# A change to a kernel

A Trainium2 kernel in raw Bass. Each change is traced through the code before it is run; then its result is given, and at the end why.

## The inputs

From the reference program:

~~~python
kernel_name = 'mk_prb_d1_jaxref_r8_5c19c8'
_drawn_inputs = setup_inputs
def setup_inputs(seed: int=0):
    np.random.seed(seed)
    _w = jnp.asarray
    def _L0_attn_setup():
        import jax, jax.numpy as jnp
        import numpy as np
        D_MODEL = 256
        N_HEADS = 16
        HEAD_DIM = D_MODEL // N_HEADS
        B, T = (2, 256)
        key = jax.random.key(seed)
        ks = jax.random.split(key, 9)
        s = 0.02
        x = jax.random.normal(ks[0], (B, T, D_MODEL), dtype=jnp.float32)
        Wq = jax.random.normal(ks[1], (N_HEADS, D_MODEL, HEAD_DIM), dtype=jnp.float32) * s
        bq = jax.random.normal(ks[2], (N_HEADS, HEAD_DIM), dtype=jnp.float32) * s
        Wk = jax.random.normal(ks[3], (N_HEADS, D_MODEL, HEAD_DIM), dtype=jnp.float32) * s
        bk = jax.random.normal(ks[4], (N_HEADS, HEAD_DIM), dtype=jnp.float32) * s
        Wv = jax.random.normal(ks[5], (N_HEADS, D_MODEL, HEAD_DIM), dtype=jnp.float32) * s
        bv = jax.random.normal(ks[6], (N_HEADS, HEAD_DIM), dtype=jnp.float32) * s
        Wo = jax.random.normal(ks[7], (D_MODEL, D_MODEL), dtype=jnp.float32) * s
        bo = jax.random.normal(ks[8], (D_MODEL,), dtype=jnp.float32) * s
        return {'x': x, 'Wq': Wq, 'bq': bq, 'Wk': Wk, 'bk': bk, 'Wv': Wv, 'bv': bv, 'Wo': Wo, 'bo': bo}
    _L0_attn_in = _L0_attn_setup()
    def _L0_ffn_setup():
        import jax, jax.numpy as jnp
        import numpy as np
        NUM_EXPERTS = 8
        TOP_K = 2
        HIDDEN = 256
        INTER = 256
        SWIGLU_LIMIT = 7.0
        BATCH, SEQ = (4, 256)
        key = jax.random.key(seed)
        k0, k1, k2, k3, k4 = jax.random.split(key, 5)
        x = jax.random.normal(k0, (BATCH, SEQ, HIDDEN), jnp.float32)
        Wr = jax.random.normal(k1, (HIDDEN, NUM_EXPERTS), jnp.float32) * 0.02
        Wg = jax.random.normal(k2, (NUM_EXPERTS, HIDDEN, INTER), jnp.float32) * 0.02
        Wu = jax.random.normal(k3, (NUM_EXPERTS, HIDDEN, INTER), jnp.float32) * 0.02
        Wd = jax.random.normal(k4, (NUM_EXPERTS, INTER, HIDDEN), jnp.float32) * 0.02
        return {'hidden_states': x, 'Wr': Wr, 'Wg': Wg, 'Wu': Wu, 'Wd': Wd}
    _L0_ffn_in = _L0_ffn_setup()
    _d = {'L0_attn_x': _L0_attn_in['x'], 'L0_attn_Wq': _L0_attn_in['Wq'], 'L0_attn_bq': _L0_attn_in['bq'], 'L0_attn_Wk': _L0_attn_in['Wk'], 'L0_attn_bk': _L0_attn_in['bk'], 'L0_attn_Wv': _L0_attn_in['Wv'], 'L0_attn_bv': _L0_attn_in['bv'], 'L0_attn_Wo': _L0_attn_in['Wo'], 'L0_attn_bo': _L0_attn_in['bo'], 'L0_ffn_Wr': _L0_ffn_in['Wr'], 'L0_ffn_Wg': _L0_ffn_in['Wg'], 'L0_ffn_Wu': _L0_ffn_in['Wu'], 'L0_ffn_Wd': _L0_ffn_in['Wd']}
    _x0 = _d['L0_attn_x']
    _d['L0_attn_x'] = jax.random.normal(jax.random.fold_in(jax.random.key(seed), 1), (2, 1024, 256), dtype=_x0.dtype)
    del _x0
    return _d
def setup_inputs(seed=0):
    import zlib
    import numpy as np
    out = dict(_drawn_inputs(seed))
    spreads = {}
    factors = {'L0_attn_Wq': 8.0,
     'L0_attn_bq': 8.0,
     'L0_attn_Wk': 8.0,
     'L0_attn_bk': 64.0,
     'L0_attn_Wv': 6.421,
     'L0_attn_bv': 8.0,
     'L0_attn_Wo': 5.035,
     'L0_attn_bo': 9.348,
     'L0_ffn_Wr': 5.46,
     'L0_ffn_Wg': 4.738,
     'L0_ffn_Wu': 4.684,
     'L0_ffn_Wd': 4.687}
    for name, (base, spread) in spreads.items():
        noise = np.random.default_rng([zlib.crc32(name.encode()), seed]).standard_normal(out[name].shape)
        drawn = base * np.exp(spread * noise) if base else spread * noise
        out[name] = jnp.asarray(drawn.astype(out[name].dtype))
    for name, factor in factors.items():
        out[name] = (out[name] * factor).astype(out[name].dtype)
    return out
~~~

## The kernel

This version passes the check below. Parts that the changes do not touch are left out, as marked.

~~~python
from contextlib import ExitStack
import concourse.bass as bass
import numpy as np
from concourse import mybir
F32 = mybir.dt.float32
BF16 = mybir.dt.bfloat16
I32 = mybir.dt.int32
U32 = mybir.dt.uint32
ALU = mybir.AluOpType
ACT = mybir.ActivationFunctionType
AX = mybir.AxisListType
P = 128
B, T, D = 2, 1024, 256
H, HD = 16, 16
E, F = 8, 256
N = B * T
NT = N // P
TB = T // P
DC = D // P
EPS = 1e-5
SCALE = HD ** -0.5
LIMIT = 7.0
NEG = -3.0e38
BANK = 512
UH = 4
G = H // UH
UNITS = B * G
PARTS = 3
Q_PARTS = (0, 1, 2, 0, 1, 0)
K_PARTS = (0, 0, 0, 1, 1, 2)
MAXROW = HD * len(Q_PARTS)
KROWS = MAXROW + PARTS
SLOTS = 3
VW = HD + 1
VROW = H * VW + 32 - VW
STEPS = [(c, j) for c in range(T // BANK) for j in range((c + 1) * BANK // P)]
NS = len(STEPS)
CHUNKS = [(h, i, s) for h in range(UH) for i in range(TB) for s in range(i * P // BANK + 1)]
NCH = len(CHUNKS)
CH_PER_STEP = 5
QKS = B * 2 * (H * HD // P) * (T // BANK)
MAX_TILES = 2 * N // P + E - 1
PAD = 4 * N
CONSTS = 6
EXPERTS_FROM, EXPERTS_TO = 21, 74
def step_span(n):
    c, j = STEPS[n]
    t0 = max(P * j, BANK * c)
    return t0, BANK * (c + 1) - t0
def diagonal(n):
    c, j = STEPS[n]
    return P * j >= BANK * c
DIAG = [sum(diagonal(m) for m in range(n)) for n in range(NS + 1)]
def qk_tile(k):
    return k // 8, k // 4 % 2, k // 2 % 2, k % 2
def make_plan():
    plan = [("ln", 0), ("ln", 1)] + [("xnt", q, c) for q in range(2) for c in range(DC)]
    for k in range(4):
        plan += [("qk", k), ("qk_lo", k)]
    plan += [("store", 0), ("store", 1), ("load", 0), ("ln", 2), ("ln", 3)]
    fill = [[("qk", 4), ("qk_lo", 4)], [("v", 0)], [("v", 1)], [("qk", 5), ("qk_lo", 5), ("store", 2)], [("v", 2)], [("v", 3)],
            [("qk", 6), ("qk_lo", 6)], [("v", 4)], [("v", 5)], [("qk", 7), ("qk_lo", 7), ("store", 3), ("load", 1)],
            [("v", 6)], [("v", 7)], [("xnt", 2, 0)], [("xnt", 2, 1)], [("xnt", 3, 0)], [("xnt", 3, 1)]]
    fill += [[("v", t)] for t in range(TB, NT)] + [[("top",)]]
    m = 0
    for f, items in enumerate(fill):
        plan += items
        upto = max(0, (f - 5)) * NCH // (len(fill) - 6)
        plan += [("nat", 0, i) for i in range(m, upto)]
        m = max(m, upto)
    plan += [("negate", 0), ("load", 2), ("neg", 0), ("route",), ("place",)]
    beside = {g: [[], [], [], [], []] for g in range(NS * UNITS + 1)}
    for k in range(8):
        beside[k][0] += [("qk", 8 + k)]
        beside[k][1] += [("qk_lo", 8 + k)]
        if k % 2:
            beside[k][2] += [("store", 4 + k // 2)]
        beside[k][3] += [("wgu", k)]
        beside[k + 9][3] += [("wd", k)]
    for i in range(NT):
        beside[3 + i * 2 // 3][4] += [("list", i)]
    beside[14][4] += [("list_load",)]
    beside[17][4] += [("token",)]
    beside[18][4] += [("gather", 0), ("gather", 1)]
    project_at = [G * NS + 1 + t // 2 for t in range(TB)]
    free = [g for g in range(EXPERTS_FROM, EXPERTS_TO) if g not in project_at[2:]]
    steps = [free[i * len(free) // MAX_TILES] for i in range(MAX_TILES)]
    beside[steps[0] - 1][4] += [("moe_x", 0)]
    for i, g in enumerate(steps):
        beside[g][0] += [("moe_gu", i)]
        beside[g][1] += [("moe_hid", i)]
        beside[g][2] += [("moe_h", i)]
        if i + 1 < MAX_TILES:
            beside[g][3] += [("moe_x", i + 1)]
        if i + 2 < MAX_TILES:
            beside[g][4] += [("gather", i + 2)]
        beside[g][4] += [("moe_y", i), ("scatter", i)]
    for t, g in enumerate(project_at):
        q = (2 if t < 2 else 0) + t % 2
        beside[g][q] += [("proj_t", t)]
        beside[g][q + 1] += [("proj", t)]
    z_from = EXPERTS_TO + 2
    for t in range(NT):
        beside[z_from + t][1] += [("z_load", t)]
        beside[z_from + t + 3][2] += [("sum", t)]
        if t < TB:
            beside[z_from + t + 3][3] += [("out", t)]
    for g in range(NS * UNITS):
        u, n = divmod(g, NS)
        chunks = [("nat", u + 1, m) for m in range(CH_PER_STEP * n, min(CH_PER_STEP * (n + 1), NCH))]
        if u + 1 == UNITS:
            chunks = []
        half = (u, 0) if n == 5 else (u - 1, 1) if n == 1 and u else None
        for q in range(UH + 1):
            plan += [("s", g, q)] if q < UH else [("pv", g - 1)] if g else []
            plan += chunks[q:q + 1]
            if chunks[q:q + 1] and chunks[q][2] == NCH - 1:
                plan += [("negate", u + 1)]
            if q == 1 and half:
                plan += [("norm", *half)]
            plan += beside[g][q]
            if q == 0 and n == NS - 2 and u + 1 < UNITS:
                plan += [("neg", u + 1)]
            if q == 0 and n == 0 and u and u + 2 < UNITS:
                plan += [("load", u + 2)]
            if g and n in (4, 0) and q == UH:
                plan += [("y_copy", (g - 1) // NS, 0 if n == 4 else 1)]
            if q == 0 and half:
                plan += [("y_t", *half)]
    last = UNITS - 1
    plan += [("pv", NS * UNITS - 1), ("y_copy", last, 1), ("y_t", last, 1), ("norm", last, 1)]
    plan += [("proj_t", TB)]
# ... lines 133 to 135 left out
PLAN = make_plan()
def bank_of(stage):
    kind = stage[0]
    if kind in ("xnt",):
        return stage[2] % 2
    if kind in ("qk", "v"):
        return stage[1] % 2
    if kind in ("route", "neg", "y_t", "moe_x", "moe_h", "moe_y", "proj_t"):
        return 0
    if kind in ("moe_gu", "proj"):
        return 1
    return None
FILLS = [[st for st in PLAN if bank_of(st) == bank] for bank in range(2)]
FILL_AT = {st: (bank, n) for bank in range(2) for n, st in enumerate(FILLS[bank])}
def build(nc, x_d, wqk_d, wvr_d, bqk_d, bv_d, wo_d, bo_d, wgu_d, wd_d, out_d):
    with ExitStack() as ctx:
        def sb(name, shape, dt=F32):
            return ctx.enter_context(nc.sbuf_tensor(name, shape, dt))
        def sem(name):
            return ctx.enter_context(nc.semaphore(name))
        xn_d = nc.dram_tensor("xn_rows", [N, D], F32).ap()
        qk_d = nc.dram_tensor("qk_parts", [2, PARTS, H, HD, N], BF16).ap()
        slot_d = nc.dram_tensor("slot_values", [MAX_TILES * P, 1], I32).ap()
        z_d = nc.dram_tensor("expert_rows", [2 * N, D], F32).ap()
        x = sb("x", [P, NT, D])
        xnt_moe = sb("xnt", [P, DC, N])
        wqk = sb("wqk", [P, 2, DC, H * HD])
# ... lines 163 to 172 left out
        stage = sb("stage", [P, 2, PARTS, T], BF16)
        resid = sb("resid", [P, 2, BANK])
        v = sb("v", [P, NT, VROW])
        packq = sb("packq", [P, SLOTS, UH, T], BF16)
        packk = sb("packk", [P, SLOTS, UH, T], BF16)
# ... lines 178 to 192 left out
        ones = sb("ones", [P, P], BF16)
# ... lines 194 to 199 left out
        top = sb("top", [P, NT, E])
# ... lines 201 to 212 left out
        place = sb("place", [P, NT, E])
# ... lines 214 to 224 left out
        token = sb("token", [P, MAX_TILES], I32)
        wgu = sb("wgu", [P, E * DC * 2 * F])
        wd = xnt_moe[:, :, :].rearrange("p c n -> p (c n)")
        xg = sb("xg", [P, 2, D])
        xgt = sb("xgt", [P, 2, DC, P])
# ... lines 230 to 235 left out
        ps_s = ctx.enter_context(nc.psum_tensor("ps_s", [P, 3, BANK], F32))
        ps_m = ctx.enter_context(nc.psum_tensor("ps_m", [P, 2, BANK], F32))
        ps_y = ctx.enter_context(nc.psum_tensor("ps_y", [P, BANK], F32))
        ps_w = ctx.enter_context(nc.psum_tensor("ps_w", [P, 2, BANK], F32))
        filled = [sem(f"filled{i}") for i in range(2)]
# ... lines 241 to 246 left out
        wd_in = sem("wd_in")
        consts = sem("consts")
        const_step = sem("const_step")
        ln_step = sem("ln_step")
        var_ready = sem("var_ready")
        rstd_ready = sem("rstd_ready")
        xn_ready = sem("xn_ready")
# ... lines 254 to 257 left out
        qk_lo = sem("qk_lo")
# ... lines 259 to 291 left out
        def wait_room(pe, stage):
            bank, n = FILL_AT[stage]
            if n:
                pe.wait_ge(freed[bank], n)
            return bank, filled[bank]
        def wait_filled(eng, stage):
            bank, n = FILL_AT[stage]
            eng.wait_ge(filled[bank], n + 1)
            return bank
        def wait_freed(eng, stage):
            bank, n = FILL_AT[stage]
            eng.wait_ge(freed[bank], n + 1)
        def walk(stages):
            for kind, *args in PLAN:
                if kind in stages:
                    stages[kind](*args)
        PACKS = 2 * len(Q_PARTS)
        def span_rows(q):
            return slice(4 * q, 4 * q + 4)
# ... lines 311 to 313 left out
            def store(w):
                b, grp, op, _ = qk_tile(2 * w)
                sp.wait_ge(qk_hi, 2 * w + 2)
                sp.wait_ge(qk_mid, 2 * w + 2)
                sp.wait_ge(qk_lo, 2 * w + 2)
                for part in range(PARTS):
                    dst = qk_d[op, part, 8 * grp:8 * grp + 8, :, T * b:T * b + T].rearrange("h d t -> (h d) t")
                    sp.dma_start(dst, stage[:, w % 2, part, :]).then_inc(qk_out[w % 2], 16)
# ... lines 322 to 333 left out
            def neg_rows(u):
                wait_freed(sp, ("neg", u))
                for part in range(PARTS):
                    dst = packq[MAXROW + part:MAXROW + part + 1, u % SLOTS, :, :]
                    sp.dma_start(dst.rearrange("o h (i t) -> o (h i) t", t=P),
                                 negt[32 * part:32 * part + 32, :]).then_inc(neg_in[u % SLOTS], 16)
            def load_wgu(e):
                w = E * DC * 2 * F // 8
                sp.dma_start(wgu[:, w * e:w * (e + 1)], wgu_d[:, w * e:w * (e + 1)]).then_inc(wgu_in, 16)
            def load_wd(e):
                w = E * DC * D // 8
                if e == 0:
                    for k in range(QKS - 2, QKS):
                        wait_freed(sp, ("qk", k))
                    for t in range(NT - 2, NT):
                        wait_freed(sp, ("v", t))
                sp.dma_start(wd[:, w * e:w * (e + 1)], wd_d[:, w * e:w * (e + 1)]).then_inc(wd_in, 16)
            def load_list():
                sp.wait_ge(list_out, 16 * 2 * NT)
                sp.dma_start(slots[:, :], slot_d.rearrange("(p i) o -> p (i o)", p=P)).then_inc(list_in, 16)
            def load_z(t):
                if t == 0:
                    for s in range(2):
                        sp.wait_ge(scatter_out[s], 16 * len(range(s, MAX_TILES, 2)))
                    for s in qk_out:
                        sp.wait_ge(s, 16 * PARTS * QKS // 4)
                if t >= 2:
                    sp.wait_ge(summed, t - 1)
                sp.dma_start(z[:, t % 2, :, :],
                             z_d[2 * P * t:2 * P * (t + 1), :].rearrange("(p k) d -> p k d", k=2)).then_inc(z_in[t % 2], 16)
            def store_out(t):
                if t < TB:
                    sp.wait_ge(summed, t + 1)
                else:
                    wait_freed(sp, ("proj", t))
                sp.dma_start(out_d[P * t:P * (t + 1), :], x[:, t, :]).then_inc(out_done, 16)
            def store_xn(q):
                sp.wait_ge(xn_ready, 4 * (q + 1))
                sp.dma_start(xn_d[P * 4 * q:P * 4 * (q + 1), :].rearrange("(t p) d -> p t d", p=P),
                             xn[:, span_rows(q), :]).then_inc(xn_out, 16)
# ... lines 374 to 382 left out
        def _(pool):
            steps = [0]
            def chain(ins):
                ins.then_inc(const_step, 1)
                steps[0] += 1
                pool.wait_ge(const_step, steps[0])
            def inverse_deviation(q):
                pool.wait_ge(var_ready, q + 1)
                pool.tensor_tensor(rstd[:, span_rows(q)], vareps[:, span_rows(q)], neghalf[:, :], ALU.pow)\
                    .then_inc(rstd_ready, 1)
# ... lines 393 to 395 left out
            chain(pool.affine_select(out=ident[:, :], in_=ident[:, :], compare_op=ALU.not_equal, fill=1.0, base=0,
                                     pattern=[[-1, P]], channel_multiplier=1))
            pool.tensor_copy(identb[:, :], ident[:, :]).then_inc(consts, 1)
            inverse_deviation(0)
            chain(pool.memset(maskrow[:, :], 0.0))
            pool.affine_select(out=maskrow[:, BANK - P:], in_=maskrow[:, BANK - P:], compare_op=ALU.is_ge, fill=NEG,
                               base=0, pattern=[[-1, P]], channel_multiplier=1).then_inc(consts, 1)
            inverse_deviation(1)
            chain(pool.memset(lower[:, :], 0.0))
            pool.affine_select(out=lower[:, :], in_=lower[:, :], compare_op=ALU.is_ge, fill=1.0, base=0,
                               pattern=[[-1, P]], channel_multiplier=1).then_inc(consts, 1)
            inverse_deviation(2)
            pool.memset(one8[:, :], 1.0)
# ... lines 409 to 412 left out
            pool.iota(iota_t[:, :], pattern=[[1, MAX_TILES]], base=0, channel_multiplier=0,
                      allow_small_or_imprecise_dtypes=True)
            pool.iota(slot_val[:, :, :], pattern=[[2 * P, NT], [1, 2]], base=0, channel_multiplier=2).then_inc(consts, 1)
            chain(pool.memset(v[:, :, :], 1.0))
            chain(pool.memset(packq[MAXROW:KROWS, :, :, :], 0.0))
            chain(pool.memset(packk[MAXROW:KROWS, :, :, :], 1.0))
            pool.memset(ones[:, :], 1.0).then_inc(consts, 1)
            def place_tokens(i):
                if i == 0:
                    pool.wait_ge(pos_ready, 1)
                    pool.wait_ge(list_init, 16)
                for k in range(2):
                    pool.indirect_dma_start(out=slot_d, out_offset=bass.IndirectOffsetOnAxis(ap=pos[:, k, i:i + 1], axis=0),
                                            in_=slot_val[:, i, k:k + 1], in_offset=None).then_inc(list_out, 16)
            def gather(i):
                if i == 0:
                    pool.wait_ge(token_ready, 1)
                    pool.wait_ge(xn_out, 16 * 4)
                if i >= 2:
                    wait_filled(pool, ("moe_x", i - 2))
                pool.indirect_dma_start(out=xg[:, i % 2, :], out_offset=None, in_=xn_d,
                                        in_offset=bass.IndirectOffsetOnAxis(ap=token[:, i:i + 1], axis=0))\
                    .then_inc(gather_in[i % 2], 16)
            def scatter(i):
                wait_freed(pool, ("moe_y", i))
                pool.indirect_dma_start(out=z_d, out_offset=bass.IndirectOffsetOnAxis(ap=slots[:, i:i + 1], axis=0),
                                        in_=yo[:, i % 2, :], in_offset=None, bounds_check=2 * N - 1, oob_is_err=False)\
                    .then_inc(scatter_out[i % 2], 16)
            def mask(g, h):
                u, n = divmod(g, NS)
                if h == UH - 1 and diagonal(n):
                    pool.wait_ge(probs_ready, UH * (g + 1))
                    cols = probs[:, g % 2, :, 0:P]
                    pool.affine_select(out=cols, in_=cols, compare_op=ALU.is_ge, fill=0.0, base=0,
                                       pattern=[[0, UH], [1, P]], channel_multiplier=-1).then_inc(probs_masked, 1)
            def zero_rows(u):
                if u >= SLOTS:
                    pool.wait_ge(scores_ready, UH * NS * (u - SLOTS + 1))
                    pool.wait_ge(probs_masked, DIAG[NS] * (u - 2))
                    pool.memset(packq[MAXROW:KROWS, u % SLOTS, :, :], 0.0).then_inc(maxrow_zero, 1)
                    pool.wait_ge(maxrow_zero, u - SLOTS + 1)
# ... lines 454 to 456 left out
            def copy_xnt(q, c):
                bank = wait_filled(act, ("xnt", q, c))
                act.copy(xnt_moe[:, c, 4 * P * q:4 * P * (q + 1)], ps_w[:, bank, :]).then_inc(freed[bank], 1)
            def qk_hi_part(k):
                _, grp, op, n = qk_tile(k)
                w = k // 2
                if k == 0:
                    act.wait_ge(wqk_in, 32)
                bank = wait_filled(act, ("qk", k))
                if w >= 2:
                    act.wait_ge(qk_out[w % 2], 16 * PARTS * (w // 2))
                act.activation(stage[:, w % 2, 0, BANK * n:BANK * (n + 1)], ps_w[:, bank, :], ACT.Identity,
                               bias=bqk[:, op, grp:grp + 1], scale=1.0).then_inc(qk_hi, 1)
            def qk_mid_part(k):
                wait_freed(act, ("qk", k))
                act.copy(stage[:, k // 2 % 2, 1, BANK * (k % 2):BANK * (k % 2 + 1)], resid[:, k % 2, :]).then_inc(qk_mid, 1)
            def gates():
                act.wait_ge(gate_logit, 1)
                act.activation(eg[:, :], dl[:, :], ACT.Exp).then_inc(gate_exp, 1)
            def exps(g, h):
                _, width = step_span(g % NS)
                k = UH * g + h
                act.wait_ge(scores_ready, k + 1)
                if g == 0 and h == 0:
                    act.wait_ge(xn_out, 16 * 4)
                if g >= 2 and h == 0:
                    act.wait_ge(pv_done, g - 1)
                act.activation(probs[:, g % 2, h, 0:width], ps_s[:, k % 3, 0:width], ACT.Exp, scale=SCALE)\
                   .then_inc(probs_ready, 1)
            def copy_y(u, c):
                act.wait_ge(pv_done, NS * u + (4 if c == 0 else NS))
                if 2 * u + c:
                    wait_filled(act, ("y_t", *divmod(2 * u + c - 1, 2)))
                act.copy(yraw[:, :], ps_y[:, :]).then_inc(y_raw, 1)
            def copy_yt(t):
                bank = wait_filled(act, ("proj_t", t))
                if t >= 2:
                    wait_filled(act, ("proj", t - 2))
                act.copy(yt[:, t % 2, :, :], ps_w[:, bank, 0:D].rearrange("p (a t) -> p a t", a=DC)).then_inc(freed[bank], 1)
            def copy_xgt(i):
                bank = wait_filled(act, ("moe_x", i))
                if i >= 2:
                    wait_filled(act, ("moe_gu", i - 2))
                act.copy(xgt[:, i % 2, :, :], ps_w[:, bank, 0:D].rearrange("p (c t) -> p c t", c=DC)).then_inc(freed[bank], 1)
            def silu_gate(i):
                bank = wait_filled(act, ("moe_gu", i))
                if i >= 2:
                    wait_freed(act, ("moe_gu", i - 2))
                act.activation(tanh[:, i % 2, :], ps_w[:, bank, 0:F], ACT.Tanh, scale=0.5).then_inc(tanh_ready, 1)
            def copy_hidt(i):
                bank = wait_filled(act, ("moe_h", i))
                if i >= 2:
                    wait_filled(act, ("moe_y", i - 2))
                act.copy(hidt[:, i % 2, :, :], ps_w[:, bank, 0:F].rearrange("p (c t) -> p c t", c=DC)).then_inc(freed[bank], 1)
            def copy_yo(i):
                bank = wait_filled(act, ("moe_y", i))
                if i >= 2:
                    act.wait_ge(scatter_out[i % 2], 16 * (i // 2))
                act.mul(yo[:, i % 2, :], ps_w[:, bank, 0:D], 0.5).then_inc(freed[bank], 1)
# ... lines 516 to 524 left out
        def _(dve):
            count = {}
            def chain(s, ins):
                ins.then_inc(s, 1)
                count[s.name] = count.get(s.name, 0) + 1
                dve.wait_ge(s, count[s.name])
# ... lines 531 to 543 left out
            def qk_resid_part(k):
                _, grp, op, n = qk_tile(k)
                bank, _ = FILL_AT[("qk", k)]
                dve.wait_ge(qk_hi, k + 1)
                if k >= 2:
                    dve.wait_ge(qk_lo, k - 1)
                dve.scalar_tensor_tensor(resid[:, k % 2, :], ps_w[:, bank, :], bqk[:, op, grp:grp + 1],
                                         stage[:, k // 2 % 2, 0, BANK * n:BANK * (n + 1)], ALU.add, ALU.subtract)\
                   .then_inc(freed[bank], 1)
            def qk_lo_part(k):
                w, n = divmod(k, 2)
                cols = slice(BANK * n, BANK * (n + 1))
                dve.wait_ge(qk_mid, k + 1)
                dve.tensor_tensor(stage[:, w % 2, 2, cols], resid[:, k % 2, :], stage[:, w % 2, 1, cols],
                                  ALU.subtract).then_inc(qk_lo, 1)
            def add_v_bias(t):
                if t == 0:
                    dve.wait_ge(wvr_in, 32)
                    dve.wait_ge(consts, CONSTS)
                bank = wait_filled(dve, ("v", t))
                dst = v[:, t, 0:H * VW].rearrange("p (h w) -> p h w", w=VW)[:, :, 0:HD]
                dve.tensor_tensor(dst, ps_w[:, bank, 0:H * HD].rearrange("p (h w) -> p h w", w=HD),
                                  bv[:, :].rearrange("p (h w) -> p h w", w=HD), ALU.add).then_inc(v_ready, 1)
                dve.tensor_copy(lg[:, t, :], ps_w[:, bank, H * HD:H * HD + E]).then_inc(freed[bank], 1)
            def row_max(u, m):
                h, i, s = CHUNKS[m]
                n = NCH * u + m
                width = min(P * (i + 1) - BANK * s, BANK)
                into = mxa[:, u % 2, h, i:i + 1] if s == 0 else mxb[:, u % 2, h, i - TB // 2:i - TB // 2 + 1]
                dve.wait_ge(nat_ready, n + 1)
                if s == i * P // BANK:
                    ins = dve.tensor_tensor_reduce(out=ps_m[:, n % 2, 0:width], in0=ps_m[:, n % 2, 0:width],
                                                   in1=maskrow[:, BANK - width:], scale=1.0, scalar=NEG,
# ... lines 577 to 580 left out
            def negate_max(u):
                dve.wait_ge(max_done, NCH * (u + 1))
                m = mxa[:, u % 2, :, :]
                chain(neg_step, dve.tensor_tensor(m[:, :, TB // 2:], m[:, :, TB // 2:], mxb[:, u % 2, :, :], ALU.max))
                if u:
                    wait_filled(dve, ("neg", u - 1))
                chain(neg_step, dve.tensor_scalar(negm[:, 0, :, :], m, -1.0, None, ALU.mult))
                chain(neg_step, dve.scalar_tensor_tensor(negr[:, :, :], m, -1.0, negm[:, 0, :, :], ALU.mult, ALU.subtract))
                chain(neg_step, dve.tensor_copy(negm[:, 1, :, :], negr[:, :, :]))
                dve.tensor_tensor(negm[:, 2, :, :], negr[:, :, :], negm[:, 1, :, :], ALU.subtract).then_inc(neg_cols, 1)
            def copy_neg(u):
                bank = wait_filled(dve, ("neg", u))
                if u:
                    dve.wait_ge(neg_in[(u - 1) % SLOTS], 16 * PARTS * ((u - 1) // SLOTS + 1))
                dve.tensor_copy(negt[0:96, :], ps_w[0:96, bank, 0:P // 2].bitcast(BF16)).then_inc(freed[bank], 1)
            def normalise(u, c):
                bank = wait_filled(dve, ("y_t", u, c))
                part = ps_w[:, bank, :].rearrange("p (t h w) -> p t h w", t=4, h=UH)
                chain(rec_ready, dve.reciprocal(rec[:, :, :], part[:, :, :, HD]))
                g = u % G
                if u == G and c == 0:
                    wait_filled(dve, ("proj_t", TB - 1))
                dst = y[:, 4 * c:4 * c + 4, UH * HD * g:UH * HD * (g + 1)].rearrange("p t (h w) -> p t h w", h=UH)
                dve.tensor_tensor(dst, part[:, :, :, 0:HD], rec[:, :, :].unsqueeze(3).to_broadcast([P, 4, UH, HD]),
                                  ALU.mult).then_inc(freed[bank], 1)
            def add_experts(t):
                dve.wait_ge(z_in[t % 2], 16 * (t // 2 + 1))
                if t < TB:
                    wait_freed(dve, ("proj", t))
                chain(sum_step, dve.scalar_tensor_tensor(x[:, t, :], z[:, t % 2, 0, :], gate[:, t, 0:1], x[:, t, :],
                                                         ALU.mult, ALU.add))
                dve.scalar_tensor_tensor(x[:, t, :], z[:, t % 2, 1, :], gate[:, t, 1:2], x[:, t, :],
                                         ALU.mult, ALU.add).then_inc(summed, 1)
            def add_projection(t):
                bank = wait_filled(dve, ("proj", t))
                if t >= TB:
                    dve.wait_ge(summed, t + 1)
                dve.tensor_tensor(x[:, t, :], ps_w[:, bank, 0:D], x[:, t, :], ALU.add).then_inc(freed[bank], 1)
# ... lines 619 to 667 left out
            def token_of_slot():
                dve.wait_ge(list_in, 16)
                chain(route_step, dve.tensor_scalar(clip[:, :], slots[:, :], float(2 * N - 1), None, ALU.min))
                dve.tensor_scalar(token[:, :], clip[:, :], 1, None, ALU.logical_shift_right).then_inc(token_ready, 1)
            def hidden(i):
                bank, _ = FILL_AT[("moe_gu", i)]
                dve.wait_ge(tanh_ready, i + 1)
                if i >= 2:
                    wait_filled(dve, ("moe_h", i - 2))
                chain(hid_step, dve.scalar_tensor_tensor(tanh[:, i % 2, :], tanh[:, i % 2, :], 1.0, ps_w[:, bank, 0:F],
                                                         ALU.add, ALU.mult))
                dve.scalar_tensor_tensor(hid[:, i % 2, :], tanh[:, i % 2, :], 2 * LIMIT, ps_w[:, bank, F:2 * F],
                                         ALU.min, ALU.mult).then_inc(freed[bank], 1)
            walk({"ln": layernorm, "qk": qk_resid_part, "qk_lo": qk_lo_part, "v": add_v_bias, "nat": row_max,
                  "negate": negate_max, "neg": copy_neg, "norm": normalise, "sum": add_experts, "proj": add_projection,
                  "top": best_two, "place": place_slots, "token": token_of_slot, "moe_hid": hidden})
        @block.tensor
        def _(pe):
            expert = {}
            def transpose_xn(q, c):
                if q == 0 and c == 0:
                    pe.wait_ge(consts, 2)
                bank, full = wait_room(pe, ("xnt", q, c))
                pe.wait_ge(xn_ready, 4 * q + 4)
                for t in range(4):
                    ins = pe.transpose(ps_w[:, bank, P * t:P * (t + 1)], xn[:, 4 * q + t, P * c:P * (c + 1)], ident[:, :])
                ins.then_inc(full, 1)
            def project_qk(k):
                b, grp, op, n = qk_tile(k)
                if k % 8 == 0:
                    pe.wait_ge(wqk_in, 32)
                    for c in range(DC):
                        wait_freed(pe, ("xnt", 2 * b + 1, c))
                bank, full = wait_room(pe, ("qk", k))
                cols = slice(T * b + BANK * n, T * b + BANK * (n + 1))
                for c in range(DC):
                    ins = pe.matmul(ps_w[:, bank, :], wqk[:, op, c, P * grp:P * (grp + 1)], xnt_moe[:, c, cols],
                                    start=c == 0, stop=c == DC - 1)
                ins.then_inc(full, 1)
            def project_v(t):
                if t == 0:
                    pe.wait_ge(wvr_in, 32)
                if t == TB:
                    for c in range(DC):
                        wait_freed(pe, ("xnt", 3, c))
                bank, full = wait_room(pe, ("v", t))
                for c in range(DC):
                    ins = pe.matmul(ps_w[:, bank, 0:H * HD + E], xnt_moe[:, c, P * t:P * (t + 1)], wvr[:, c, :],
                                    start=c == 0, stop=c == DC - 1)
                ins.then_inc(full, 1)
            def route():
                pe.wait_ge(hots_ready, 1)
                bank, full = wait_room(pe, ("route",))
                pe.matmul(ps_w[:, bank, 0:P], lower[:, :], hots[:, :, :], start=True, stop=False, skip_group_check=True)
                for t in range(NT - 1):
# ... lines 723 to 726 left out
                for t in range(NT):
                    ins = pe.matmul(ps_w[:, bank, P:P + E], ones[:, :], hots[:, t, :], start=False, stop=t == NT - 1,
                                    skip_group_check=True)
                ins.then_inc(full, 1)
            def natural(u, m):
                h, i, s = CHUNKS[m]
                n = NCH * u + m
                width = min(P * (i + 1) - BANK * s, BANK)
                if m == 0:
                    pe.wait_ge(consts, CONSTS)
                    pe.wait_ge(pack_in[u % SLOTS], 16 * PACKS * (u // SLOTS + 1))
                    if u >= SLOTS:
                        pe.wait_ge(maxrow_zero, u - SLOTS + 1)
# ... lines 740 to 744 left out
            def transpose_neg(u):
                pe.wait_ge(neg_cols, u + 1)
                bank, full = wait_room(pe, ("neg", u))
                pe.transpose(ps_w[0:96, bank, 0:P // 2].bitcast(BF16), negm[:, :, :, :].rearrange("p a h i -> p (a h i)"),
                             identb[:, :]).then_inc(full, 1)
            def scores(g, h):
                u, n = divmod(g, NS)
                t0, width = step_span(n)
                j = STEPS[n][1]
                k = UH * g + h
                if n == 0 and h == 0:
                    pe.wait_ge(neg_in[u % SLOTS], 16 * PARTS * (u // SLOTS + 1))
                if k >= 3:
                    pe.wait_ge(probs_ready, k - 2)
                pe.matmul(ps_s[:, k % 3, 0:width], packk[0:KROWS, u % SLOTS, h, P * j:P * (j + 1)],
                          packq[0:KROWS, u % SLOTS, h, t0:t0 + width], start=True, stop=True).then_inc(scores_ready, 1)
# ... lines 761 to 778 left out
            def transpose_y(u, c):
                pe.wait_ge(y_raw, 2 * u + c + 1)
                bank, full = wait_room(pe, ("y_t", u, c))
                for t in range(4):
                    ins = pe.transpose(ps_w[:, bank, P * t:P * (t + 1)], yraw[:, P * t:P * (t + 1)], ident[:, :])
                ins.then_inc(full, 1)
            def transpose_heads(t):
                if t % TB == 0:
                    wait_freed(pe, ("y_t", G * (t // TB) + G - 1, 1))
                bank, full = wait_room(pe, ("proj_t", t))
                for c in range(DC):
                    ins = pe.transpose(ps_w[:, bank, P * c:P * (c + 1)], y[:, t % TB, P * c:P * (c + 1)], ident[:, :])
                ins.then_inc(full, 1)
            def project(t):
                if t == 0:
                    pe.wait_ge(wo_in, 32)
                wait_freed(pe, ("proj_t", t))
                bank, full = wait_room(pe, ("proj", t))
                for c in range(DC):
                    ins = pe.matmul(ps_w[:, bank, 0:D], yt[:, t % 2, c, :], wo[:, c, :], start=c == 0, stop=c == DC - 1)
                ins.then_inc(full, 1)
            def transpose_rows(i):
                pe.wait_ge(gather_in[i % 2], 16 * (i // 2 + 1))
                bank, full = wait_room(pe, ("moe_x", i))
                for c in range(DC):
                    ins = pe.transpose(ps_w[:, bank, P * c:P * (c + 1)], xg[:, i % 2, P * c:P * (c + 1)], ident[:, :])
                ins.then_inc(full, 1)
            def gate_up(i):
                if i == 0:
                    pe.wait_ge(eid_ready, 1)
                    pe.wait_ge(wgu_in, 16 * 8)
                    pe.wait_ge(wd_in, 16 * 8)
                expert[i] = pe.value_load(eid[0:1, i:i + 1], min_val=0, max_val=E - 1)
                wait_freed(pe, ("moe_x", i))
                bank, full = wait_room(pe, ("moe_gu", i))
                for c in range(DC):
                    ins = pe.matmul(ps_w[:, bank, :], xgt[:, i % 2, c, :],
                                    wgu[:, bass.ds(expert[i] * (DC * 2 * F) + c * 2 * F, 2 * F)],
                                    start=c == 0, stop=c == DC - 1)
                ins.then_inc(full, 1)
            def transpose_hidden(i):
                wait_freed(pe, ("moe_gu", i))
                bank, full = wait_room(pe, ("moe_h", i))
                for c in range(DC):
                    ins = pe.transpose(ps_w[:, bank, P * c:P * (c + 1)], hid[:, i % 2, P * c:P * (c + 1)], ident[:, :])
                ins.then_inc(full, 1)
            def down(i):
                wait_freed(pe, ("moe_h", i))
                bank, full = wait_room(pe, ("moe_y", i))
                for c in range(DC):
                    ins = pe.matmul(ps_w[:, bank, 0:D], hidt[:, i % 2, c, :],
                                    wd[:, bass.ds(expert[i] * (DC * D) + c * D, D)], start=c == 0, stop=c == DC - 1)
                ins.then_inc(full, 1)
            walk({"xnt": transpose_xn, "qk": project_qk, "v": project_v, "route": route, "nat": natural,
                  "neg": transpose_neg, "s": scores, "pv": weigh_v, "y_t": transpose_y, "proj_t": transpose_heads,
                  "proj": project, "moe_x": transpose_rows, "moe_gu": gate_up, "moe_h": transpose_hidden,
                  "moe_y": down})
_SHAPES = {
    "x": (N, D), "wqk": (P, 2, DC, H * HD), "wvr": (P, DC, H * HD + E), "bqk": (P, 2, 2), "bv": (H * HD,),
    "wo": (P, DC, D), "bo": (D,), "wgu": (P, E * DC * 2 * F), "wd": (P, E * DC * D),
}
def kernel(**inputs):
# ... lines 841 to 843 left out
    def chunked(w):
        return w.reshape(-1, P, w.shape[-1]).transpose(1, 0, 2)
    def heads(w):
        return w.transpose(1, 0, 2).reshape(D, H * HD)
    def experts(w):
        return np.stack([chunked(m) for m in w], axis=1).reshape(P, -1)
# ... lines 850 to 862 left out
    args = {k: nc.dram_tensor(f"in_{k}", _SHAPES[k], F32, kind="ExternalInput").ap() for k in _SHAPES}
    out = nc.dram_tensor("out", (N, D), F32, kind="ExternalOutput").ap()
# ... lines 865 to 869 left out
~~~

## The check

Each version is built for the chip and then run in the instruction-level simulator with its race detector on. The run must end, and the outputs must be finite and agree with the reference within bounds. A version can fail by a data race, a semaphore race, a deadlock, NaN or inf, wrong values, a read of memory that it has not written, or a refusal by the build. The simulator fills memory that was never written with NaN and refuses most reads of bytes that still belong to an earlier tile.

## Change 1, to the kernel above

~~~diff
--- before.py
+++ after.py
@@ -37,12 +37,14 @@
 NS = len(STEPS)
 CHUNKS = [(h, i, s) for h in range(UH) for i in range(TB) for s in range(i * P // BANK + 1)]
 NCH = len(CHUNKS)
-CH_PER_STEP = 5
+SPS = UH + 1
 QKS = B * 2 * (H * HD // P) * (T // BANK)
 MAX_TILES = 2 * N // P + E - 1
 PAD = 4 * N
 CONSTS = 6
-EXPERTS_FROM, EXPERTS_TO = 21, 74
+LIST_FROM, LIST_TO = 3 * SPS, 12 * SPS
+EXPERTS_FROM, EXPERTS_TO = 17 * SPS, 86 * SPS
+SUM_FROM = EXPERTS_TO + 8
 def step_span(n):
     c, j = STEPS[n]
     t0 = max(P * j, BANK * c)
@@ -55,78 +57,88 @@
     return k // 8, k // 4 % 2, k // 2 % 2, k % 2
 def make_plan():
     plan = [("ln", 0), ("ln", 1)] + [("xnt", q, c) for q in range(2) for c in range(DC)]
+    def qk(k):
+        return [("qk_first", k), ("qk", k), ("qk_lo", k)]
     for k in range(4):
-        plan += [("qk", k), ("qk_lo", k)]
-    plan += [("store", 0), ("store", 1), ("load", 0), ("ln", 2), ("ln", 3)]
-    fill = [[("qk", 4), ("qk_lo", 4)], [("v", 0)], [("v", 1)], [("qk", 5), ("qk_lo", 5), ("store", 2)], [("v", 2)], [("v", 3)],
-            [("qk", 6), ("qk_lo", 6)], [("v", 4)], [("v", 5)], [("qk", 7), ("qk_lo", 7), ("store", 3), ("load", 1)],
-            [("v", 6)], [("v", 7)], [("xnt", 2, 0)], [("xnt", 2, 1)], [("xnt", 3, 0)], [("xnt", 3, 1)]]
-    fill += [[("v", t)] for t in range(TB, NT)] + [[("top",)]]
-    m = 0
-    for f, items in enumerate(fill):
-        plan += items
-        upto = max(0, (f - 5)) * NCH // (len(fill) - 6)
-        plan += [("nat", 0, i) for i in range(m, upto)]
-        m = max(m, upto)
-    plan += [("negate", 0), ("load", 2), ("neg", 0), ("route",), ("place",)]
-    beside = {g: [[], [], [], [], []] for g in range(NS * UNITS + 1)}
+        plan += qk(k)
+    plan += [("store", 0), ("store", 1), ("load", 0), ("ln", 2)] + qk(4) + qk(5)
+    plan += [("store", 2), ("ln", 3), ("v", 0), ("v", 1)] + qk(6) + qk(7) + [("store", 3), ("load", 1)]
+    plan += [("xnt", q, c) for q in range(2, 4) for c in range(DC)] + [("v", 2), ("v", 3)]
+    side = [("v", t) for t in range(4, NT)]
+    for m in range(NCH):
+        plan += [("nat", 0, m)]
+        if m % 3 == 2 and side:
+            plan += [side.pop(0)]
+    plan += side + [("negate", 0), ("neg", 0), ("load", 2), ("top",)]
+    last_slot = NS * UNITS * SPS
+    beside = [[] for _ in range(last_slot)]
+    def at(slot, *stages):
+        beside[min(slot, last_slot - 1)].extend(stages)
+    at(1, ("route",))
+    at(2, ("place",))
     for k in range(8):
-        beside[k][0] += [("qk", 8 + k)]
-        beside[k][1] += [("qk_lo", 8 + k)]
+        s = SPS * (k + 1) + 1
+        at(s, ("qk_first", 8 + k))
+        at(s + 1, ("qk", 8 + k))
+        at(s + 2, ("qk_lo", 8 + k))
         if k % 2:
-            beside[k][2] += [("store", 4 + k // 2)]
-        beside[k][3] += [("wgu", k)]
-        beside[k + 9][3] += [("wd", k)]
+            at(s + 3, ("store", 4 + k // 2))
+    for k in range(8):
+        at(SPS * (k + 9), ("wgu", k))
+        at(SPS * (k + 9) + 3, ("wd", k))
     for i in range(NT):
-        beside[3 + i * 2 // 3][4] += [("list", i)]
-    beside[14][4] += [("list_load",)]
-    beside[17][4] += [("token",)]
-    beside[18][4] += [("gather", 0), ("gather", 1)]
-    project_at = [G * NS + 1 + t // 2 for t in range(TB)]
-    free = [g for g in range(EXPERTS_FROM, EXPERTS_TO) if g not in project_at[2:]]
-    steps = [free[i * len(free) // MAX_TILES] for i in range(MAX_TILES)]
-    beside[steps[0] - 1][4] += [("moe_x", 0)]
-    for i, g in enumerate(steps):
-        beside[g][0] += [("moe_gu", i)]
-        beside[g][1] += [("moe_hid", i)]
-        beside[g][2] += [("moe_h", i)]
-        if i + 1 < MAX_TILES:
-            beside[g][3] += [("moe_x", i + 1)]
+        at(LIST_FROM + i * (LIST_TO - LIST_FROM) // NT, ("list", i))
+    at(LIST_TO + 2, ("list_load",))
+    at(LIST_TO + 14, ("token",))
+    at(LIST_TO + 15, ("gather", 0), ("gather", 1))
+    project_from = SPS * (G * NS + 1) + 2
+    for t in range(TB):
+        at(project_from + 2 * t, ("proj_t", t))
+        at(project_from + 2 * t + 1, ("proj", t))
+    free = [s for s in range(EXPERTS_FROM, EXPERTS_TO) if not project_from - 3 < s < project_from + 2 * TB]
+    for i in range(MAX_TILES):
+        s = free[i * len(free) // MAX_TILES]
+        at(s, ("moe_x", i))
         if i + 2 < MAX_TILES:
-            beside[g][4] += [("gather", i + 2)]
-        beside[g][4] += [("moe_y", i), ("scatter", i)]
-    for t, g in enumerate(project_at):
-        q = (2 if t < 2 else 0) + t % 2
-        beside[g][q] += [("proj_t", t)]
-        beside[g][q + 1] += [("proj", t)]
-    z_from = EXPERTS_TO + 2
+            at(s, ("gather", i + 2))
+        at(s + 1, ("moe_gu_first", i))
+        at(s + 2, ("moe_gu", i))
+        at(s + 3, ("moe_hid", i))
+        at(s + 4, ("moe_h", i))
+        at(s + 6, ("moe_y", i), ("scatter", i))
     for t in range(NT):
-        beside[z_from + t][1] += [("z_load", t)]
-        beside[z_from + t + 3][2] += [("sum", t)]
+        at(SUM_FROM + t * (last_slot - SUM_FROM - 12) // NT, ("z_load", t))
+        at(SUM_FROM + t * (last_slot - SUM_FROM - 12) // NT + 9, ("sum", t))
         if t < TB:
-            beside[z_from + t + 3][3] += [("out", t)]
+            at(SUM_FROM + t * (last_slot - SUM_FROM - 12) // NT + 9, ("out", t))
+    naturals = [("nat", u, m) for u in range(1, UNITS) for m in range(NCH)]
+    lead = NS - 2
+    chunk_at = [i * lead * SPS // NCH if i < NCH else SPS * (lead + (i - NCH) // 4) + (i - NCH) % 4
+                for i in range(len(naturals))]
+    chunks = [[] for _ in range(last_slot)]
+    for s, stage in zip(chunk_at, naturals):
+        chunks[s].append(stage)
     for g in range(NS * UNITS):
         u, n = divmod(g, NS)
-        chunks = [("nat", u + 1, m) for m in range(CH_PER_STEP * n, min(CH_PER_STEP * (n + 1), NCH))]
-        if u + 1 == UNITS:
-            chunks = []
         half = (u, 0) if n == 5 else (u - 1, 1) if n == 1 and u else None
-        for q in range(UH + 1):
+        for q in range(SPS):
+            slot = SPS * g + q
             plan += [("s", g, q)] if q < UH else [("pv", g - 1)] if g else []
-            plan += chunks[q:q + 1]
-            if chunks[q:q + 1] and chunks[q][2] == NCH - 1:
-                plan += [("negate", u + 1)]
+            plan += chunks[slot]
+            for _, unit, m in chunks[slot]:
+                if m == NCH - 1:
+                    plan += [("negate", unit)]
             if q == 1 and half:
                 plan += [("norm", *half)]
-            plan += beside[g][q]
+            if q == 0 and half:
+                plan += [("y_t", *half)]
+            plan += beside[slot]
             if q == 0 and n == NS - 2 and u + 1 < UNITS:
                 plan += [("neg", u + 1)]
             if q == 0 and n == 0 and u and u + 2 < UNITS:
                 plan += [("load", u + 2)]
             if g and n in (4, 0) and q == UH:
                 plan += [("y_copy", (g - 1) // NS, 0 if n == 4 else 1)]
-            if q == 0 and half:
-                plan += [("y_t", *half)]
     last = UNITS - 1
     plan += [("pv", NS * UNITS - 1), ("y_copy", last, 1), ("y_t", last, 1), ("norm", last, 1)]
     plan += [("proj_t", TB)]
@@ -247,6 +259,7 @@
         wd_in = sem("wd_in")
         consts = sem("consts")
         const_step = sem("const_step")
+        first_rows = sem("first_rows")
         ln_step = sem("ln_step")
         var_ready = sem("var_ready")
         rstd_ready = sem("rstd_ready")
@@ -413,10 +426,9 @@
             pool.iota(iota_t[:, :], pattern=[[1, MAX_TILES]], base=0, channel_multiplier=0,
                       allow_small_or_imprecise_dtypes=True)
             pool.iota(slot_val[:, :, :], pattern=[[2 * P, NT], [1, 2]], base=0, channel_multiplier=2).then_inc(consts, 1)
-            chain(pool.memset(v[:, :, :], 1.0))
-            chain(pool.memset(packq[MAXROW:KROWS, :, :, :], 0.0))
-            chain(pool.memset(packk[MAXROW:KROWS, :, :, :], 1.0))
-            pool.memset(ones[:, :], 1.0).then_inc(consts, 1)
+            chain(pool.memset(ones[:, :], 1.0))
+            chain(pool.memset(packq[MAXROW:KROWS, 1:, :, :], 0.0))
+            pool.memset(packk[MAXROW:KROWS, 1:, :, :], 1.0).then_inc(consts, 1)
             def place_tokens(i):
                 if i == 0:
                     pool.wait_ge(pos_ready, 1)
@@ -559,7 +571,6 @@
             def add_v_bias(t):
                 if t == 0:
                     dve.wait_ge(wvr_in, 32)
-                    dve.wait_ge(consts, CONSTS)
                 bank = wait_filled(dve, ("v", t))
                 dst = v[:, t, 0:H * VW].rearrange("p (h w) -> p h w", w=VW)[:, :, 0:HD]
                 dve.tensor_tensor(dst, ps_w[:, bank, 0:H * HD].rearrange("p (h w) -> p h w", w=HD),
@@ -570,6 +581,8 @@
                 n = NCH * u + m
                 width = min(P * (i + 1) - BANK * s, BANK)
                 into = mxa[:, u % 2, h, i:i + 1] if s == 0 else mxb[:, u % 2, h, i - TB // 2:i - TB // 2 + 1]
+                if n == 0:
+                    dve.wait_ge(consts, 3)
                 dve.wait_ge(nat_ready, n + 1)
                 if s == i * P // BANK:
                     ins = dve.tensor_tensor_reduce(out=ps_m[:, n % 2, 0:width], in0=ps_m[:, n % 2, 0:width],
@@ -678,6 +691,10 @@
                                                          ALU.add, ALU.mult))
                 dve.scalar_tensor_tensor(hid[:, i % 2, :], tanh[:, i % 2, :], 2 * LIMIT, ps_w[:, bank, F:2 * F],
                                          ALU.min, ALU.mult).then_inc(freed[bank], 1)
+            dve.memset(v[:, :, 0:H * VW].rearrange("p t (h w) -> p t h w", w=VW)[:, :, :, HD:VW], 1.0)
+            dve.memset(v[:, :, H * VW:VROW], 1.0)
+            dve.memset(packq[MAXROW:KROWS, 0, :, :], 0.0)
+            dve.memset(packk[MAXROW:KROWS, 0, :, :], 1.0).then_inc(first_rows, 1)
             walk({"ln": layernorm, "qk": qk_resid_part, "qk_lo": qk_lo_part, "v": add_v_bias, "nat": row_max,
                   "negate": negate_max, "neg": copy_neg, "norm": normalise, "sum": add_experts, "proj": add_projection,
                   "top": best_two, "place": place_slots, "token": token_of_slot, "moe_hid": hidden})
@@ -692,18 +709,22 @@
                 for t in range(4):
                     ins = pe.transpose(ps_w[:, bank, P * t:P * (t + 1)], xn[:, 4 * q + t, P * c:P * (c + 1)], ident[:, :])
                 ins.then_inc(full, 1)
-            def project_qk(k):
+            def qk_product(k, c):
                 b, grp, op, n = qk_tile(k)
+                bank, _ = FILL_AT[("qk", k)]
+                cols = slice(T * b + BANK * n, T * b + BANK * (n + 1))
+                return pe.matmul(ps_w[:, bank, :], wqk[:, op, c, P * grp:P * (grp + 1)], xnt_moe[:, c, cols],
+                                 start=c == 0, stop=c == DC - 1)
+            def project_qk_first(k):
+                b = qk_tile(k)[0]
                 if k % 8 == 0:
                     pe.wait_ge(wqk_in, 32)
                     for c in range(DC):
                         wait_freed(pe, ("xnt", 2 * b + 1, c))
-                bank, full = wait_room(pe, ("qk", k))
-                cols = slice(T * b + BANK * n, T * b + BANK * (n + 1))
-                for c in range(DC):
-                    ins = pe.matmul(ps_w[:, bank, :], wqk[:, op, c, P * grp:P * (grp + 1)], xnt_moe[:, c, cols],
-                                    start=c == 0, stop=c == DC - 1)
-                ins.then_inc(full, 1)
+                wait_room(pe, ("qk", k))
+                qk_product(k, 0)
+            def project_qk(k):
+                qk_product(k, 1).then_inc(filled[FILL_AT[("qk", k)][0]], 1)
             def project_v(t):
                 if t == 0:
                     pe.wait_ge(wvr_in, 32)
@@ -733,7 +754,10 @@
                 n = NCH * u + m
                 width = min(P * (i + 1) - BANK * s, BANK)
                 if m == 0:
-                    pe.wait_ge(consts, CONSTS)
+                    if u == 0:
+                        pe.wait_ge(first_rows, 1)
+                    elif u == 1:
+                        pe.wait_ge(consts, CONSTS)
                     pe.wait_ge(pack_in[u % SLOTS], 16 * PACKS * (u // SLOTS + 1))
                     if u >= SLOTS:
                         pe.wait_ge(maxrow_zero, u - SLOTS + 1)
@@ -803,19 +827,22 @@
                 for c in range(DC):
                     ins = pe.transpose(ps_w[:, bank, P * c:P * (c + 1)], xg[:, i % 2, P * c:P * (c + 1)], ident[:, :])
                 ins.then_inc(full, 1)
-            def gate_up(i):
+            def gu_product(i, c):
+                bank, _ = FILL_AT[("moe_gu", i)]
+                return pe.matmul(ps_w[:, bank, :], xgt[:, i % 2, c, :],
+                                 wgu[:, bass.ds(expert[i] * (DC * 2 * F) + c * 2 * F, 2 * F)],
+                                 start=c == 0, stop=c == DC - 1)
+            def gate_up_first(i):
                 if i == 0:
                     pe.wait_ge(eid_ready, 1)
                     pe.wait_ge(wgu_in, 16 * 8)
                     pe.wait_ge(wd_in, 16 * 8)
                 expert[i] = pe.value_load(eid[0:1, i:i + 1], min_val=0, max_val=E - 1)
                 wait_freed(pe, ("moe_x", i))
-                bank, full = wait_room(pe, ("moe_gu", i))
-                for c in range(DC):
-                    ins = pe.matmul(ps_w[:, bank, :], xgt[:, i % 2, c, :],
-                                    wgu[:, bass.ds(expert[i] * (DC * 2 * F) + c * 2 * F, 2 * F)],
-                                    start=c == 0, stop=c == DC - 1)
-                ins.then_inc(full, 1)
+                wait_room(pe, ("moe_gu", i))
+                gu_product(i, 0)
+            def gate_up(i):
+                gu_product(i, 1).then_inc(filled[FILL_AT[("moe_gu", i)][0]], 1)
             def transpose_hidden(i):
                 wait_freed(pe, ("moe_gu", i))
                 bank, full = wait_room(pe, ("moe_h", i))
@@ -829,9 +856,9 @@
                     ins = pe.matmul(ps_w[:, bank, 0:D], hidt[:, i % 2, c, :],
                                     wd[:, bass.ds(expert[i] * (DC * D) + c * D, D)], start=c == 0, stop=c == DC - 1)
                 ins.then_inc(full, 1)
-            walk({"xnt": transpose_xn, "qk": project_qk, "v": project_v, "route": route, "nat": natural,
+            walk({"xnt": transpose_xn, "qk_first": project_qk_first, "qk": project_qk, "v": project_v, "route": route, "nat": natural,
                   "neg": transpose_neg, "s": scores, "pv": weigh_v, "y_t": transpose_y, "proj_t": transpose_heads,
-                  "proj": project, "moe_x": transpose_rows, "moe_gu": gate_up, "moe_h": transpose_hidden,
+                  "proj": project, "moe_x": transpose_rows, "moe_gu_first": gate_up_first, "moe_gu": gate_up, "moe_h": transpose_hidden,
                   "moe_y": down})
 _SHAPES = {
     "x": (N, D), "wqk": (P, 2, DC, H * HD), "wvr": (P, DC, H * HD + E), "bqk": (P, 2, 2), "bv": (H * HD,),
~~~

### Trace

1. The hunks in order.
 - Constants: `CH_PER_STEP` goes. `SPS = 5`, `LIST_FROM/TO = 15, 60`, `EXPERTS_FROM/TO = 85, 430` and `SUM_FROM = 438` come, counted in slots.
 - `make_plan`: a new order for every engine's queue. `qk` and `moe_gu` gain a `_first` half; `y_t` moves ahead of `beside`; `nat` chunks run further ahead.
 - New semaphore `first_rows`.
 - Pool constants: `v` and slot 0 of rows 96 to 98 of `packq`/`packk` leave Pool.
 - `add_v_bias` loses its `consts` wait; `row_max` gains `consts >= 3`.
 - DVE gains four memsets on `v`, `packq` and `packk`.
 - PE: `project_qk` and `gate_up` are split (`ps_w` banks); `natural` waits on `first_rows` or `consts`.
 - The PE walk table gains the two `_first` kinds.

2. Constants. The printed increments of `consts` are identb, maskrow, lower, `slot_val` and the last Pool memset: five. `CONSTS` is 6, so one lies in left-out lines. Maskrow's is then number 2 or 3, and `dve.wait_ge(consts, 3)` covers it either way. The last memset still carries the final increment, so `CONSTS` is reached.

3. Does DVE or PE now read Pool constants too early? `route` on PE reads `lower` and `ones`. `chunk_at[0]` is 0, so nat(1, 0) stands in slot 0 with `elif u == 1: pe.wait_ge(consts, CONSTS)`, and `at(1, ("route",))` follows. `place_slots` works from the filled route bank, hence after that wait. `best_two` is left out, so which constants it reads is not settled here.

4. New memsets. In `v`, columns HD:VW of each head and 272:287 are disjoint from what `add_v_bias` writes (0:HD). Rows 96:99 of pack slot 0 are written by DVE with `.then_inc(first_rows, 1)`, and nat(0, 0) waits for it. Slots 1 and 2 stay with Pool, under `consts`. `neg_rows(0)` overwrites row 96 and up only after `wait_freed(sp, ("neg", 0))`, behind all unit-0 maxima. Partition start 96 with three rows, bf16, is an ordinary SBUF output. These accesses are covered.

5. Split groups. qk_first(8+k) sits at slot 5(k+1)+1 and its second half at the next slot. For k = 0 these are slots 6 and 7, for k = 7 slots 41 and 42. Does another fill of the same bank come between? Within the slots y_t and neg occur only at q = 0, so none does. moe_gu_first at s+1 and moe_gu at s+2 use bank 1, whose only other user in slots 85 and up is `proj` at 248 to 262; `free` leaves out s = 245 to 262. For s = 244 the halves are at 245 and 246, for s = 263 at 264 and 265. No fill intrudes.

6. Lookahead of `nat`. NCH is 4·(4·1 + 4·2) = 48 and NS is 12. Unit 1 takes slots 0 to 48, then four chunks per step: nat(2, 0) at slot 50, nat(3, 0) at slot 110, nat(7, 47) at slot 408. load(3) is at slot 60, and neg(7) is at 410 after negate(7) at 408. `mxa[u % 2]` is reused only after the older unit's negate. Pack slots are reloaded a unit before use, so this spacing holds.

7. Deadlock by plan order. Queues that walk one PLAN cannot lock while each wait names an earlier stage. Does any wait name a later one? `wait_room` waits on `freed[bank]` for all earlier fills of that bank. The release for `y_t` is `normalise`, from stage `("norm", ...)`, which is planned one slot after `y_t`: `if q == 1 and half:` against `if q == 0 and half:`. A bank-0 fill placed between them on PE therefore waits for a later stage.

8. Can a fill fall between them? The new text adds `plan += [("y_t", *half)]` and then `plan += beside[slot]`. Before the change `y_t` came last in its q = 0 block, after `beside`. Now a bank-0 stage in `beside` of a q = 0 slot with `half` set comes between. Half slots are 60u+25, and 60u+5 for u of at least 1: 25, 65, 85, 125, and so on.

9. Early half slots. Slot 25: qk stages sit at q = 1, 2, 3 only, so no bank fill. Slot 65: `wgu`, no bank. Slot 85: `free[0]` is `EXPERTS_FROM` = 17·5 = 85, so `at(s, ("moe_x", i))` puts moe_x(0) there. g = 17 gives `divmod(17, 12)` = (1, 5), so `half = (1, 0)`. `bank_of` gives 0 for both `y_t` and `moe_x`.

10. Slot 85 on PE: s(17, 0), nat(2, 28), y_t(1, 0), moe_x(0). transpose_rows(0) runs `wait_room(pe, ("moe_x", 0))`. The fill just before it in `FILLS[0]` is y_t(1, 0), so `freed[0]` must include the increment at the end of normalise(1, 0). PE stops here until DVE reaches that instruction.

11. Does DVE reach it? Slot 86 is planned as s(17, 1), then `chunks[86]`, then norm(1, 0). The chunk with i = 77 has (77-48)//4 = 7 and (77-48)%4 = 1, so its slot is 5·17+1 = 86, and it is nat(2, 77-48) = nat(2, 29). DVE walks `"nat": row_max` before `"norm": normalise`. In row_max n = 96+29 = 125, so `dve.wait_ge(nat_ready, n + 1)` asks for 126.

12. Who supplies 126? natural(2, 29) on PE, in slot 86, queued behind moe_x(0). Lines 740 to 744, which hold natural's increment, are left out; row_max's one-per-chunk count shows that chunk 125 supplies the 126th. PE has issued chunks 0 to 124 only. PE waits for norm(1, 0), DVE waits for nat(2, 29) ahead of norm(1, 0), and nat(2, 29) stands behind PE's wait. The Trainium skill's overview page says each engine has its own instruction stream and synchronises only through semaphores, so nothing steps over either wait.

13. Could something else raise `freed[0]`? ACT raises it for moe_x, proj_t, xnt, moe_h and moe_y only after their fills. Other DVE stages release their own fills. The count before y_t(1, 0) cannot exceed the earlier fills, so the cycle does not depend on timing.

14. Remaining places. norm(4, 0) at slot 266 waits for proj_t(7) at slot 261, earlier. z_load(0) at 438 follows the last scatter at 427. z_load(t) waits for sum(t-2), whose own load is earlier on SP. load_wd(0) at slot 48 follows qk 15 at slot 42. These close.

15. Weighing. Memory accesses and accumulation groups check out on the printed lines. The order y_t(1, 0), moe_x(0), nat(2, 29), norm(1, 0) puts PE and DVE in a cycle at slots 85 and 86 on every schedule. The forecast is that the run stops in a deadlock before any output is stored.

Verdict before the run: it deadlocks (chance of passing: 4 in 100).

### Result

The version deadlocked.

~~~text
DeadlockException: Deadlock detected!
simulate(): machine quiescent with 31 timeline(s) still parked — deadlock:
  core 0 I-1217: parked on SemWait { wait: SyncWait { sync_type: semaphore, id: 100, ant_name: Some("filled0"), wait_mode: sem_ge_imm, wait_value: Some(27), wait_reg: None }, receive_overhead_ns: 8 }
  core 0 I-202: parked on SemWait { wait: SyncWait { sync_type: semaphore, id: 102, ant_name: Some("freed0"), wait_mode: sem_ge_imm, wait_value: Some(37), wait_reg: None }, receive_overhead_ns: 0 }
  core 0 I-3056: parked on SemWait { wait: SyncWait { sync_type: semaphore, id: 132, ant_name: Some("nat_ready"), wait_mode: sem_ge_imm, wait_value: Some(126), wait_reg: None }, receive_overhead_ns: 7 }
[cut]
~~~

## Trying a fix

Steps 10 to 12 found it. `nat_ready` 126 is row_max(2, 29); `filled0` 27 awaits moe_x(0), bank 0's fill 26 counted from zero; `freed0` 37 is neg_rows(2). The listing is cut. Putting `y_t` after `beside[slot]` cures every half slot.

~~~diff
--- before.py
+++ after.py
@@ -131,7 +131,7 @@
             if q == 1 and half:
                 plan += [("norm", *half)]
+            plan += beside[slot]
             if q == 0 and half:
                 plan += [("y_t", *half)]
-            plan += beside[slot]
             if q == 0 and n == NS - 2 and u + 1 < UNITS:
                 plan += [("neg", u + 1)]
~~~

With `beside` first, moe_x(0) waits only for earlier fills, and between `y_t` and `norm` PE meets only scores and `nat` chunks, so DVE reaches `norm`. The `neg` stage stands at n = 10, never a half slot, and fill counts follow the plan by themselves. The remaining risk is a hidden second fault: `best_two`, left out, may read a constant that the dropped `consts` wait covered. A pass is likely. Chance of passing: 77 in 100.

The patched version passed the check.

The pass confirms that the cycle is gone and that it hid no second fault which this check finds, `best_two`'s constants included; the patched version was not run on a chip. The patch cures the fault, since PE no longer has a bank-0 fill between `y_t` and its `norm`. It gives up `y_t` ahead of `beside[slot]`. Keeping bank-0 stages out of half slots was another place to mend.

## Why change 1 failed

In a plan that every engine walks, waits that name only earlier stages, or an earlier link of their own stage, cannot lock. A wait on a later stage locks if the engine that must satisfy it first needs work queued behind that wait. `wait_room` asks for the release of every earlier fill of the bank, and `y_t` is released by `norm`. Before the change, `y_t` came after `beside[g][q]`, with no bank-0 fill before `norm`.

A chip would likely hang too (not run): the Trainium skill's hang page lists unsatisfiable semaphore waits as a cause.

The trace in hindsight. The forecast was right. Steps 7 to 12 decided it. Step 13's claim that the wait cannot be met early recounts: 25 fills precede y_t(1, 0), and 26 releases are needed.

Step 12 inferred `natural`'s increment, which stands in left-out lines, from `row_max`'s count; the printed wait for 126 fits it. PE's own wait on `freed0` is not among the printed lines, but the three printed waits fit it.

Step 6 is loose where it says that pack slots are reloaded a unit before use: load(3) at slot 60 comes ten steps before its first reader, nat(3, 0) at slot 110, and a unit has twelve. The verdict did not rest on this. Step 3 left `best_two`'s constants open and took `place_slots` on its dependence on the route bank, also left out. The deadlock does not settle those, but the patched version, whose patch touches only the plan and so leaves those lines unchanged, passed the check.

To carry over. When stages are reordered in a plan that every engine walks, check for each fill of a shared buffer, such as a PSUM bank, that the releasing engine can reach the release without a wait, direct or through another engine, on work queued behind the next fill of that buffer. Planning the releasing stage before the next fill gives this, so long as no other wait names a later stage.
